# A change to a kernel

A Trainium2 kernel in raw Bass. Each change is traced through the code before it is run; then its result is given, and at the end why.

## The inputs

From the reference program:

~~~python
kernel_name = 'mk_xattn_ffn_d4_seqx_r8_81a8c9'
~~~

The reference program's inputs, by name, type and shape:

~~~text
x: float32 [8, 128, 512]
ctx_4096: float32 [8, 128, 512]
itok_BxS2_0_2047: int32 [8, 128]
mask_1x1xSxS2_ff0: float32 [1, 1, 128, 128]
L0_xattn_Wq: float32 [512, 512]
L0_xattn_Wk: float32 [512, 128]
L0_xattn_Wv: float32 [512, 128]
L0_xattn_Wo: float32 [512, 512]
L0_ffn_gate_t: int32 [1792, 512]
L0_ffn_up_t: int32 [1792, 512]
L0_ffn_down_t: int32 [512, 1792]
L0_ffn_gate_s: float32 [1792]
L0_ffn_up_s: float32 [1792]
L0_ffn_down_s: float32 [512]
L1_xattn_Wq: float32 [512, 4096]
L1_xattn_Wk: float32 [512, 1024]
L1_xattn_Wv: float32 [512, 1024]
L1_xattn_Wo: float32 [4096, 512]
L1_xattn_q_norm_w: float32 [128]
L1_xattn_k_norm_w: float32 [128]
L1_ffn_router_w: float32 [8, 512]
L1_ffn_router_b: float32 [8]
L1_ffn_A: float32 [8, 16, 512]
L1_ffn_Bm: float32 [8, 512, 16]
L2_xattn_Wq: float32 [512, 512]
L2_xattn_Wk: float32 [512, 128]
L2_xattn_Wv: float32 [512, 128]
L2_xattn_Wo: float32 [512, 512]
L2_ffn_W_gate: float32 [512, 8]
L2_ffn_b_gate: float32 [8]
L2_ffn_W_e: float32 [8, 512, 512]
L2_ffn_b_e: float32 [8, 512]
L3_xattn_q_proj_w: float32 [4096, 512]
L3_xattn_k_proj_w: float32 [1024, 512]
L3_xattn_v_proj_w: float32 [1024, 512]
L3_xattn_o_proj_w: float32 [512, 4096]
L3_xattn_q_norm_w: float32 [128]
L3_xattn_k_norm_w: float32 [128]
L3_ffn_base_w: float32 [512, 512]
L3_ffn_base_b: float32 [512]
L3_ffn_A: float32 [64, 512]
L3_ffn_B: float32 [16, 512, 64]
L3_ffn_router_w: float32 [16, 512]
~~~

## The kernel

This version passes the check below. Parts that the changes do not touch are left out, as marked.

~~~python
from contextlib import ExitStack
import numpy as np
import concourse.bass as bass
from concourse import mybir
F32 = mybir.dt.float32
F16 = mybir.dt.float16
BF16 = mybir.dt.bfloat16
I32 = mybir.dt.int32
U32 = mybir.dt.uint32
ALU = mybir.AluOpType
ACT = mybir.ActivationFunctionType
AXX = mybir.AxisListType.X
P = 128
B = 8
S = 128
# ... lines 16 to 19 left out
HPG = 4
ND = 16
# ... lines 22 to 29 left out
UNSCALE = 1.0 / WSCALE
QKV = DC * (HPG * P) + DC * 2 * P
WOUT = HPG * D
MAX_SCALE = 64.0
# ... lines 34 to 42 left out
for _name, _n in (("ident", P), ("max_head", HPG), ("iota", 16), ("gate_s", FC), ("up_s", FC),
# ... lines 44 to 48 left out
def weight_items():
    items, qkv, out = [], 0, 0
    def a(name, i, n, scaled=True):
        nonlocal qkv
        items.append((name, i, n, "qkv", qkv, scaled))
        qkv += 1
    def o(name, i, n, scaled=True):
        nonlocal out
        items.append((name, i, n, "out", out, scaled))
# ... lines 58 to 87 left out
    return items
ITEMS = weight_items()
NUMBER = {(name, i): k for k, (name, i, *_rest) in enumerate(ITEMS)}
PIECES = 4
# ... lines 92 to 98 stand in the diff
def piece_of(k, p):
    w = ITEMS[k][2] // PIECES
    return slice(p * w, (p + 1) * w)
CTX_AT = {0: (1,), 3: (2,), 4: (3,), 6: (4, 5), 7: (6, 7)}
# ... lines 103 to 109 stand in the diff
def ffn0_pieces(v):
    j, q = divmod(v, 4)
    if j + 1 < FP:
        k = NUMBER["w_ffn0", j + 1]
# ... lines 114 to 147 left out
TILES, LATE = (2, 1), (0, 1)
# ... lines 149 to 157 left out
NARROW_LOADS = [{b: NUMBER[item] + 2 for item, b in t.items()} for t in (
# ... lines 159 to 173 left out
def build(nc, ins, out):
    ctx = ExitStack()
    with ctx:
        def sb(name, shape, dt):
            return ctx.enter_context(nc.sbuf_tensor(name, [P] + shape, dt))
        def sem(name):
            return ctx.enter_context(nc.semaphore(name))
# ... lines 181 to 225 left out
        ropek_a, ropek_b = sb("ropek_a", [P], F32), sb("ropek_b", [P], F32)
        posf = sb("posf", [B], F32)
        angle, turns, red = (sb(n, [B, 2, 8], F32) for n in ("angle", "turns", "red"))
# ... lines 229 to 235 stand in the diff
        max_parts = sb("max_parts", [4 * P], F16)
        max_slots = max_parts[:, :].rearrange("p (c s m j h t) -> p s j t m c h", s=4, m=2, j=2, h=HPG, t=2)[:, 3, 0]
        bd_flat = bd_lo[:, :, :].rearrange("p a b -> p (a b)")
# ... lines 239 to 244 left out
        def max_rows(b):
            return q_home[b % 3][96:128, :].rearrange("p (c h t) -> p h c t", c=4, h=HPG)
        q_parts = hid_flat[:, :].bitcast(F16)
        p16 = hid_flat[:, :].bitcast(F16)
        def p_part(part, h, tiles):
            at = part * tiles * HPG * S
            return p16[:, at:at + tiles * HPG * S].rearrange("p (j h t) -> p j h t", j=tiles, h=HPG)[:, :, h, :]
        def p_turned_slot(s, tiles):
            return 0 if tiles == 2 else s % 2 * 2 * HPG * S
        def p_turned_part(s, part, j, tiles):
            at = p_turned_slot(s, tiles) + (part * tiles + j) * HPG * S
            return pT_flat[:, at:at + HPG * S]
        k_parts = squares[:, 0:512].bitcast(F16)
        q_part_slots = q_parts.rearrange("p (c s m d) -> p s m c d", m=2, s=4, d=ND)
# ... lines 259 to 298 left out
        bank = [ctx.enter_context(nc.psum_tensor(f"bank{i}", [P, 512], F32)) for i in range(8)]
        Q, KV, S0, S1, PT0, PT1, O, Y = range(8)
# ... lines 301 to 304 left out
        def gate_unit(v):
            j, ch, hf = v // 4, v // 2 % 2, v % 2
# ... lines 307 to 309 left out
        def s_bank(b, g):
            return bank[(S0, KV, PT0, PT1)[g % 4] if b == 0 else (S0, KV if g < 4 else Q)[g % 2]]
        def o_bank(t):
            return bank[(S1, O, Y)[t % 3]]
        def halves16(q):
            return bank[q][:, :].bitcast(F16)
        def c(name):
            a, b = COLS[name]
            return const[:, a:b]
        ident = c("ident")
        def landed(k, p):
            src = raw[:, k % 2, 0:ITEMS[k][2]]
            if not ITEMS[k][5] and ITEMS[k][0] != "w_ffn0d":
                src = src.bitcast(I32)
            return src[:, piece_of(k, p)], WSCALE if ITEMS[k][5] else 1.0
# ... lines 325 to 327 left out
        x_loaded = [sem(f"x_loaded{i}") for i in range(4)]
        const_loaded, expert_b_loaded, pos_loaded, wgate2_loaded = (
            sem(n) for n in ("const_loaded", "expert_b_loaded", "pos_loaded", "wgate2_loaded"))
        ctx_loaded = [sem(f"ctx_loaded{i}") for i in range(4)]
        first_scaled, first_low = sem("first_scaled"), sem("first_low")
        raw_loaded = [sem(f"raw_loaded{i}") for i in range(2)]
        hi_split, split_done = sem("hi_split"), sem("split_done")
        ctx_hi_split, ctx_split, wgate2_split = sem("ctx_hi_split"), sem("ctx_split"), sem("wgate2_split")
        qkv_used, out_used = sem("qkv_used"), sem("out_used")
        w_comb_ready = sem("w_comb_ready")
        ln_stats = sem("ln_stats")
        ln_aggr, ln_est, ln_act, ln_newton, ln_shift, ln_norm, ln_T, ln_hi, ln_lo = (
            sem(n) for n in ("ln_aggr", "ln_est", "ln_act", "ln_newton", "ln_shift", "ln_norm", "ln_T", "ln_hi", "ln_lo"))
        (w_kvproj, w_qproj, w_sums, w_scores, w_attn, w_out) = (
            sem("w_" + n) for n in ("kvproj", "qproj", "sums", "scores", "attn", "outp"))
        w_sqlo = sem("w_sqlo")
        w_turned_hi, w_turned = sem("w_turned_hi"), sem("w_turned")
        w_kturned = [sem(f"w_kturned{i}") for i in range(2)]
        (w_exp, w_sqq, w_log, w_rms0, w_vhi, w_phi, w_qhi, w_khi, w_ohi) = (
            sem("w_" + n) for n in ("exp", "sqq", "log", "rms0", "vhi", "phi", "qhi", "khi", "ohi"))
        (w_masked, w_rowmax, w_max, w_inv, w_meank, w_meanq, w_newton, w_vlo, w_plo, w_qlo, w_klo, w_olo, w_y) = (
            sem("w_" + n) for n in ("masked", "rowmax", "max", "inv", "meank", "meanq", "newton", "vlo", "plo",
                                    "qlo", "klo", "olo", "y"))
        (nb_projq, nb_proj, nb_maxT, nb_oT, nb_out) = (
            sem("nb_" + n) for n in ("projq", "proj", "maxT", "oT", "outp"))
        nb_qturned, nb_kturned, nb_kzero = sem("nb_qturned"), sem("nb_kturned"), sem("nb_kzero")
        (ng_scores, ng_turned, ng_attn) = (sem("ng_" + n) for n in ("scores", "turned", "attn"))
        (nb_vhi, nb_qhi, nb_khi, nb_ohi, ng_exp) = (
            sem(n) for n in ("nb_vhi", "nb_qhi", "nb_khi", "nb_ohi", "ng_exp"))
        (nb_vlo, nb_rope_q, nb_rope_k, nb_qlo, nb_klo, nb_max_hi, nb_max_lo, nb_max_rows, nb_inv, nb_on, nb_olo,
# ... lines 358 to 363 stand in the diff
        angles, sines = sem("angles"), sem("sines")
        f0_gu, f0_y, f0_silu, f0_hid, f0_split, down_scaled, f0_add = (
            sem("f0_" + n) for n in ("gu", "y", "silu", "hid", "split", "down_scaled", "add"))
        f0_split_hi = sem("f0_split_hi")
        rt_z, rt_copy, rt_step, rt_exp, rt_done = (sem("rt_" + n) for n in ("z", "copy", "step", "exp", "done"))
        mx_mixed, mx_T, mx_hi, mx_lo, mx_y, mx_add, base_b_added = (
            sem("mx_" + n) for n in ("mixed", "T", "hi", "lo", "y", "add", "base_b_added"))
        e_y, e_tmp, e_relu, e_add = (sem("e_" + n) for n in ("y", "tmp", "relu", "add"))
        stored = sem("stored")
        block = ctx.enter_context(nc.Block())
        @block.sync
        def _(sp):
            sp.dma_start(pos[:, :], ins["pos"]).then_inc(pos_loaded, 16)
            def load_x(q):
                sp.dma_start(x[:, 2 * q:2 * q + 2, :], ins["x"][:, 2 * q:2 * q + 2, :]).then_inc(x_loaded[q], 16)
            def load_ctx(h):
                sp.dma_start(ctx_raw[h], ins["ctxT"][h]).then_inc(ctx_loaded[h], 16)
            load_x(0)
            sp.dma_start(raw[:, 0, :], ins["w_qkv0"][0]).then_inc(raw_loaded[0], 16)
            sp.dma_start(const[:, :], ins["const"]).then_inc(const_loaded, 16)
# ... lines 384 to 388 left out
            def load(k, name, i):
# ... lines 390 to 392 left out
                sp.dma_start(dst, ins[name][i]).then_inc(raw_loaded[k % 2], 16)
            def load_item(k):
                name, i = ITEMS[k][0:2]
                if k == 2:
                    sp.wait_ge(first_low, 1)
                if k >= 2:
                    sp.wait_ge(split_done, k - 1)
                load(k, name, i)
            def turn_probs(n, s):
                U = n * UNITS + s
                runs = HPG * TILES[n]
                if U:
                    sp.wait_ge(w_attn, U if n == 0 else max(U - 1, UNITS))
                at = p_turned_slot(s, TILES[n])
                sp.wait_ge(w_phi, U + 1)
                sp.dma_start_transpose(pT_flat[:, at:at + runs * S].rearrange("p (r t) -> p r t", r=runs),
                                       p16[:, 0:runs * S]).then_inc(w_turned_hi, 16)
                at += runs * S
                sp.wait_ge(w_plo, U + 1)
                sp.dma_start_transpose(pT_flat[:, at:at + runs * S].rearrange("p (r t) -> p r t", r=runs),
                                       p16[:, runs * S:2 * runs * S]).then_inc(w_turned, 16)
            def turn_narrow(n, b):
                BB = n * B + b
                if b == 0:
                    sp.wait_ge(n_consts, n + 1)
# ... lines 418 to 423 stand in the diff
            def narrow(n, last):
                for b in range(B):
                    turn_narrow(n, b)
                    if n == 0 and b == 2:
                        sp.wait_ge(ctx_split, B)
                        sp.dma_start(expert_b[:, :, :], ins["expert_b"]).then_inc(expert_b_loaded, 16)
# ... lines 430 to 433 left out
            def turn_keys(n, u):
                U = n * UNITS + u
                runs = 2 * TILES[n]
                sp.wait_ge(w_khi, U + 1)
                sp.wait_ge(w_klo, U + 1)
                if U >= 2:
                    sp.wait_ge(w_scores, U - 1)
                sp.dma_start_transpose(kT[:, u % 2, 0:runs * S].rearrange("p (r t) -> p r t", r=runs),
                                       k16[:, u % 2, 0:runs * P]).then_inc(w_kturned[u % 2], 16)
            for k in range(1, min(NARROW_LOADS[0].values())):
                load_item(k)
                if k == 2:
                    sp.dma_start(wgate2[:, :], ins["wgate2"]).then_inc(wgate2_loaded, 16)
# ... lines 447 to 463 left out
            for b in range(B):
                sp.wait_ge(mx_add, B + b + 1)
                sp.dma_start(out[:, b, :], x[:, b, :]).then_inc(stored, 16)
            sp.wait_ge(stored, 16 * B)
        @block.gpsimd
        def _(pool):
            def ones(n):
# ... lines 471 to 474 left out
                for m in range(2):
                    op = pool.memset(k_part_slots[:, 3, m], MAX_SCALE)
                op.then_inc(nb_kzero, 1)
            def zeros(n):
                if n:
                    pool.wait_ge(ln_T, (4 * n + 1) * B)
                for m in range(2):
                    op = pool.memset(q_part_slots[:, 3, m], 0.0)
                op.then_inc(n_consts, 1)
            def ctx_low(b):
                pool.wait_ge(ctx_hi_split, b + 1)
                pool.tensor_tensor(ctxT_lo[:, :, b * S:(b + 1) * S], expert_b[:, b, :].rearrange("p (c t) -> p c t", c=DC),
                                   ctxT_hi[:, :, b * S:(b + 1) * S], ALU.subtract).then_inc(ctx_split, 1)
            def roped_q(b):
                pool.wait_ge(nb_rope_q, b + 1)
# ... lines 490 to 497 left out
            def q_lo(b):
                pool.wait_ge(nb_qhi, b + 1)
                pool.tensor_tensor(q_part_slots[:, 1], qn[:, :].rearrange("p (m c d) -> p m c d", m=2, d=ND),
                                   q_part_slots[:, 0], ALU.subtract).then_inc(nb_qparts, 1)
            def k_lo(b):
# ... lines 503 to 508 stand in the diff
                if j >= 4:
                    pool.wait_ge(ng_attn, J - 3)
                p32, hi, lo = p_ring(j)
                pool.tensor_tensor(lo, p32, hi, ALU.subtract).then_inc(ng_plo, 1)
            def narrow(n, rope):
                if rope:
                    roped_q(0)
# ... lines 516 to 521 stand in the diff
                    if rope and b == -1 and g in CTX_AT:
                        for t in CTX_AT[g]:
                            ctx_low(t)
                    if j >= 0:
                        probs_lo(n, j)
                    if rope and g == 2 and p < B:
# ... lines 528 to 537 stand in the diff
            pool.wait_ge(raw_loaded[0], 16)
            src, scale = landed(0, 1)
            hi, lo = split_to(0, 1)
            scaled = rope_flat[:, 0:QKV // PIECES]
            pool.tensor_scalar(scaled, src, scale, 1.0, ALU.mult, ALU.mult).then_inc(first_scaled, 1)
            pool.wait_ge(first_scaled, 1)
            pool.wait_ge(hi_split, 2)
            pool.tensor_tensor(lo, scaled, hi, ALU.subtract).then_inc(first_low, 1)
            ctx_low(0)
            pool.wait_ge(const_loaded, 16)
            pool.tensor_copy(ident_16[:, :], ident)
# ... lines 549 to 553 left out
            pool.tensor_tensor(wgate2_lo[:, :], wgate2[:, :], wgate2_hi[:, :], ALU.subtract).then_inc(wgate2_split, 1)
# ... lines 555 to 562 left out
        def _(pe):
# ... lines 564 to 585 left out
            def turn_tile(n, b):
# ... lines 587 to 595 left out
                slot = ln_slot(n, b)
# ... lines 597 to 601 left out
            def narrow(n, name, filler):
# ... lines 603 to 607 left out
                def proj_q(b, chunks):
                    if chunks[0] == 0:
                        pe.wait_ge(ln_lo, 2 * n * 2 * B + b + 1)
                        if b:
                            pe.wait_ge(nb_rope_q if n == 0 else nb_qlo, b)
                        if b >= 3:
                            pe.wait_ge(ng_max, (n * B + b - 1) * G)
                    mm = passes(bank[Q][:, :], [(xnT_hi[:, k, tok(b)], xnT_lo[:, k, tok(b)], wqh[:, k, :], wql[:, k, :])
# ... lines 616 to 618 left out
                def proj_kv(b, chunks=(0, 1, 2, 3)):
                    if n == 0 and chunks[0] == 0:
                        pe.wait_ge(ctx_split, b + 1)
                    if b and chunks[0] == 0:
                        pe.wait_ge(ng_max, (n * B + b - 1) * G + (6 if b == 1 else 4))
                        pe.wait_ge(nb_vlo, n * B + b)
                        if n == 1:
                            pe.wait_ge(nb_klo, b)
                    mm = passes(bank[KV][:, 0:256], [(ctxT_hi[:, k, tok(b)], ctxT_lo[:, k, tok(b)], wkh[:, k, :],
                                                      wkl[:, k, :]) for k in chunks], start=chunks[0] == 0,
                                stop=chunks[-1] == 3)
                    if chunks[-1] == 3:
                        mm.then_inc(nb_proj, 1)
                    if b == B - 1 and chunks[-1] == 3:
                        pe.wait_ge(nb_proj, (n + 1) * B)
                        pe.sem_inc(qkv_used, 1)
                def scores(b, e):
                    BB = n * B + b
                    J = BB * G + e
                    if e == 0:
                        pe.wait_ge(nb_vlo, BB + 1)
                        pe.wait_ge(nb_qturned, 16 * (BB + 1))
                        pe.wait_ge(nb_kturned, 16 * (BB + 1))
                        if b:
                            pe.wait_ge(nb_max_rows, BB)
                            pe.wait_ge(nb_max_rows_act, BB)
                    if n == 1 and b == 0 and e == 2:
                        pe.wait_ge(ln_lo, 4 * n * B + 6)
                    if b == 0 and e >= 4:
                        pe.wait_ge(ng_max, J - 3)
                    elif b:
                        pe.wait_ge(ng_max, J - 1)
                    if 1 <= b < B - 1 and e == 5:
                        pe.wait_ge(nb_rope_q if n == 0 else nb_qlo, b + 2)
                    ch, two = divmod(e, 2)
                    for i in range(2):
                        at = (ch * HPG + 2 * two + i) * P
                        mm = pe.matmul(s_bank(b, e)[:, i * 256:(i + 1) * 256], qst(b)[:, at:at + P],
                                       kst(b)[:, ch].rearrange("p m t -> p (m t)"), start=True, stop=True)
                    mm.then_inc(ng_scores, 1)
                def turn_max(b):
                    pe.wait_ge(nb_max_lo, n * B + b + 1)
                    if b == 0:
                        pe.wait_ge(nb_rope_q if n == 0 else nb_qlo, 2)
                    for to in (S0, Q):
                        for ch in range(4):
                            mm = pe.transpose(halves16(to)[:, ch * P:(ch + 1) * P], max_parts[:, ch * P:(ch + 1) * P],
                                              ident_16[:, :])
                    mm.then_inc(nb_maxT, 1)
                def turned_scores(j):
                    b, g = divmod(j, G)
                    if g == 0:
                        pe.wait_ge(nb_max_rows, n * B + b + 1)
                        pe.wait_ge(nb_max_rows_act, n * B + b + 1)
                    if j >= 2:
                        pe.wait_ge(ng_exp, n * UNITS + j - 1)
                    m, ch = divmod(g, 4)
                    pe.matmul(bank[PT0 + j % 2][:, :], kst(b)[:, ch, m, :], qst(b)[:, ch * 512:(ch + 1) * 512],
                              start=True, stop=True).then_inc(ng_turned, 1)
                def attend(j):
# ... lines 679 to 681 left out
                    if g == 0:
# ... lines 683 to 686 left out
                        if b >= 2:
                            pe.wait_ge(nb_y, BB - 1)
# ... lines 689 to 692 left out
                    for h in range(HPG):
                        at = (g % 4 * HPG + h) * (ND + 1)
                        mm = passes(o_bank(2 * b + g // 4)[:, at:at + ND + 1],
# ... lines 696 to 717 left out
                def early(b):
# ... lines 719 to 722 left out
                    if b == 5 and n == 1:
                        proj_kv(0)
                if n == 0:
# ... lines 726 to 730 left out
                    proj_kv(0)
                else:
                    normed(4, early)
                for j in range(-G, UNITS + 4):
                    b, g = divmod(j, G)
                    f, p = b + 1, b + 2
                    if 0 <= j < UNITS:
# ... lines 738 to 744 stand in the diff
                        proj_q(p, PROJ_Q_AT[g])
                    if n == 0 and b == -1 and g in (1, 3, 4):
                        for t in {1: (2, 3), 3: (4, 5), 4: (6, 7)}[g]:
                            turn_tile(0, t)
# ... lines 749 to 758 stand in the diff
                        out_proj(b - 1, OUT_PROJ_AT[g])
                    if b == B - 1 and g >= 3:
                        turn_tile(4 * n + 1, g - 3)
                    if b == B and g < 3:
# ... lines 763 to 765 left out
            def gate_up(v, parts=(0, 1)):
                j, ch, hf = gate_unit(v)
                slot = ITEMS[NUMBER["w_ffn0", j]][4] % 2
# ... lines 769 to 772 left out
                for part in parts:
                    a = part * 1024 + ch * 512
                    mm = passes(bank[2 * (v % 2) + part][:, :],
                                [(wa_hi[:, slot, a + k * P:a + (k + 1) * P], wa_lo[:, slot, a + k * P:a + (k + 1) * P],
# ... lines 777 to 789 left out
            def ffn0():
                def down_proj(j, b):
                    slot = ITEMS[NUMBER["w_ffn0d", j]][4] % 2
# ... lines 793 to 815 left out
                pe.wait_ge(nb_y, B)
# ... lines 817 to 847 left out
            def wide(n, ln, name, tiles):
                par_a, par_o = ITEMS[NUMBER["w_qkv" + name, 0]][4] % 2, ITEMS[NUMBER["w_out" + name, 0]][4] % 2
                width = tiles * S
                def scores(U, s):
                    pe.wait_ge(w_kturned[s % 2], 16 * (U // 2 + 1))
                    if s >= 1:
                        pe.wait_ge(w_exp, U)
                    half, b = s // 4 % 2, s % 4
                    for h in range(HPG):
                        bk, at = divmod(h * width, 512)
                        q = slice(h * 512 + b * S, h * 512 + (b + 1) * S)
                        mm = passes(bank[S0 + bk][:, at:at + width],
                                    [(qh_hi[:, half, q], qh_lo[:, half, q], kT[:, s % 2, 0:width], kT[:, s % 2, width:2 * width])])
                    mm.then_inc(w_scores, 1)
# ... lines 862 to 1001 left out
            def turn_mixed(n, b, chunks):
# ... lines 1003 to 1005 left out
                for k in range(chunks):
                    at = bank[b % 2 if n == 0 else k // 4]
                    mm = pe.transpose(at[:, k % 4 * P:(k % 4 + 1) * P], mixed[:, b % 2, k * P:(k + 1) * P], ident)
                mm.then_inc(mx_T, 1)
            def ffn1():
                slot = ITEMS[NUMBER["w_ffn1", 0]][4] % 2
# ... lines 1012 to 1027 left out
            def expert(r):
                e, b = ffn2_tile(r)
                slot = ITEMS[NUMBER["w_ffn2", e]][4] % 2
# ... lines 1031 to 1084 left out
            def ffn3():
                slot = ITEMS[NUMBER["w_ffn3a", 0]][4] % 2
# ... lines 1087 to 1136 left out
        def _(act):
            def high(k, p):
                name, index, n, kind, slot, scaled = ITEMS[k]
                if p == 0:
# ... lines 1141 to 1144 left out
                    if slot >= 2:
                        act.wait_ge(qkv_used if kind == "qkv" else out_used, slot - 1)
                src, scale = landed(k, p)
                act.activation(split_to(k, p)[0], src, ACT.Copy, scale=scale).then_inc(hi_split, 1)
            def inverse_roots(n, g):
# ... lines 1150 to 1153 left out
                act.activation(ln_r0[:, lo:hi], ln_log[:, lo:hi], ACT.Exp, scale=-0.5).then_inc(ln_act, 1)
            def tile_high(n, b):
                act.wait_ge(ln_T, n * B + b + 1)
                act.activation(xnT_hi[:, :, b * S:(b + 1) * S],
                               ln_bank(n, b)[:, :].rearrange("p (c t) -> p c t", c=DC), ACT.Copy).then_inc(ln_hi, 1)
            def flow_norm(n, g):
                lo, hi = LN_GROUPS[n][g]
                act.wait_ge(ln_shift, flow_link(n, g) + 1)
                for b in range(lo, hi):
                    if b >= 4:
                        act.wait_ge(ln_T, n * B + b - 3)
                    act.activation(flow_slot[b % 4], x[:, b, :], ACT.Identity, bias=ln_b[:, b:b + 1],
                                   scale=ln_r[:, b:b + 1]).then_inc(ln_norm, 1)
# ... lines 1167 to 1172 left out
            def ctx_high(b):
                act.wait_ge(ctx_loaded[b // 2], 16)
                act.activation(ctxT_hi[:, :, b * S:(b + 1) * S], expert_b[:, b, :].rearrange("p (c t) -> p c t", c=DC),
                               ACT.Copy).then_inc(ctx_hi_split, 1)
            def narrow(n, rope):
                def q_part(b):
                    BB = n * B + b
                    if b:
                        act.wait_ge(nb_qturned, 16 * BB)
                    if rope:
                        act.wait_ge(nb_qn, b + 1)
                        src, scale = qn[:, :], 1.0
# ... lines 1185 to 1191 stand in the diff
                def k_part(b):
                    BB = n * B + b
                    if b:
                        act.wait_ge(nb_kturned, 16 * BB)
                    else:
                        act.wait_ge(nb_kzero, n + 1)
                    if rope:
                        act.wait_ge(nb_kn, b + 1)
                        src, scale = kn[:, 0:P], 1.0
                    else:
                        src, scale = bank[KV][:, 0:P], UNSCALE
                    for slot in (0, 1):
                        op = act.activation(k_part_slots[:, slot], src.rearrange("p (m c d) -> p m c d", m=2, d=ND), ACT.Copy,
                                            scale=scale)
                    op.then_inc(nb_khi, 1)
                def v_part(b):
                    BB = n * B + b
                    act.wait_ge(nb_proj, BB + 1)
                    if rope:
                        act.wait_ge(nb_rope_k, b + 1)
                    if b >= 4:
                        act.wait_ge(ng_attn, (BB - 3) * G)
                    act.activation(vn_hi[:, b % 4, :, 0:ND], bank[KV][:, P:2 * P].rearrange("p (g d) -> p g d", d=ND), ACT.Copy,
                                   scale=UNSCALE).then_inc(nb_vhi, 1)
# ... lines 1216 to 1224 stand in the diff
                    if J == 0:
                        act.wait_ge(ln_T, B)
                    if j >= 4:
# ... lines 1228 to 1232 left out
                def out_hi(b):
# ... lines 1234 to 1236 left out
                    act.activation(oT_hi[:, :], o_bank(2 * b + 1)[:, :], ACT.Copy).then_inc(nb_ohi, 1)
                q_part(0)
                v_part(0)
                k_part(0)
# ... lines 1241 to 1243 left out
                for j in range(-G, UNITS + 4):
                    b, g = divmod(j, G)
                    f, p = b + 1, b + 2
                    if n == 0 and b == -1:
# ... lines 1248 to 1262 left out
                        if g == 5:
                            tile_high(0, 6)
                            tile_high(0, 7)
                            for t in range(4, B):
# ... lines 1267 to 1279 stand in the diff
                        q_part(p)
                    ln = 4 * n + 1
                    if b == B - 1:
# ... lines 1283 to 1292 left out
                    for k, pc in narrow_pieces(n, j):
                        high(k, pc)
# ... lines 1295 to 1300 left out
            def gate(v):
                j, ch, hf = gate_unit(v)
# ... lines 1303 to 1305 left out
                cc = 2 * j + ch
                act.activation(silu[:, v % 2, :], bank[2 * (v % 2)][:, :], ACT.Silu,
                               scale=c("gate_s")[:, cc:cc + 1]).then_inc(f0_silu, 1)
# ... lines 1309 to 1318 left out
            def wide(n, tiles):
                width = tiles * S
                nr = 4 + tiles
                def queries(p):
# ... lines 1323 to 1325 left out
                    act.activation(squares[:, 0:512], q_bank(p)[:, :], ACT.Square, scale=UNSCALE)
                    act.activation(sq_hi, q_bank(p)[:, :], ACT.Square, scale=UNSCALE).then_inc(w_sqq, 1)
                    act.activation(qh_hi[:, p // 4 % 2, p % 4 * 512:(p % 4 + 1) * 512], q_bank(p)[:, :], ACT.Copy,
                                   scale=w_comb[:, n:n + 1]).then_inc(w_qhi, 1)
                def root(chain, lo, hi):
                    act.activation(rms_log[:, lo:hi], rms_a[:, lo:hi], ACT.Ln).then_inc(w_log, 1)
                    act.wait_ge(w_log, n * CHAINS + chain)
                    act.activation(rms_r0[:, lo:hi], rms_log[:, lo:hi], ACT.Exp, scale=-0.5).then_inc(w_rms0, 1)
# ... lines 1334 to 1336 left out
                def keys_hi(u, chain):
# ... lines 1338 to 1341 left out
                    for j in range(tiles):
                        op = act.activation(k16[:, u % 2, j * P:(j + 1) * P], kv_bank(u)[:, 2 * j * P:(2 * j + 1) * P], ACT.Copy,
                                            scale=rms_r[:, (u - 2) % 8, 4 + j:5 + j])
                    op.then_inc(w_khi, 1)
                def keys_of(u):
# ... lines 1347 to 1350 left out
                    act.activation(v_hi[:, u % 4, 0:width].rearrange("p (j s) -> p j s", j=tiles), kv[:, :, P:2 * P],
                                   ACT.Copy, scale=UNSCALE).then_inc(w_vhi, 1)
# ... lines 1353 to 1384 left out
                def step(s):
# ... lines 1386 to 1389 left out
                    def soft():
                        if s < UNITS:
# ... lines 1392 to 1394 left out
                            for h in range(HPG):
                                bk, at = divmod(h * width, 512)
                                if tiles == 2:
                                    src, scale = bank[S0 + bk][:, at:at + width], rms_r[:, ring + h, s % 4:s % 4 + 1]
                                else:
                                    src, scale = masked[:, h * S:(h + 1) * S], 1.0
# ... lines 1401 to 1462 left out
            def router(n, E, low, soft):
                if n == 2:
                    for q in range(2):
                        act.wait_ge(rt_done, B + q + 2)
                        act.activation(down[:, 4 * q:4 * q + 4, 0:low], quad(q)[:, :, E:E + low], ACT.Copy,
                                       scale=0.5 * UNSCALE).then_inc(rt_copy, 1)
# ... lines 1469 to 1475 left out
            def mix(n, chunks):
                for b in range(B):
# ... lines 1478 to 1480 left out
                    for k in range(0, chunks, 4):
                        w = min(4, chunks - k) * P
                        src = bank[b % 2 if n == 0 else k // 4]
# ... lines 1484 to 1532 left out
        def _(dve):
            def low(k, p):
                dve.wait_ge(hi_split, PIECES * k + p + 1)
                src, scale = landed(k, p)
# ... lines 1537 to 1540 left out
            def scale_down(j):
                k = NUMBER["w_ffn0d", j]
                dve.wait_ge(raw_loaded[k % 2], 16 * (k // 2 + 1))
                src = raw[:, k % 2, 0:1024].rearrange("p (c n) -> p c n", c=2)
# ... lines 1545 to 1552 left out
            def tile_stats(b, written, count):
                dve.wait_ge(written, count)
                dve.bn_stats(stats[:, b, :], x[:, b, :]).then_inc(ln_stats, 1)
# ... lines 1556 to 1574 left out
            def norm_tile(n, b):
# ... lines 1576 to 1580 left out
                slot = ln_slot(n, b)
# ... lines 1582 to 1587 left out
            def low_part(n, b):
                dve.wait_ge(ln_hi, n * B + b + 1)
                dve.tensor_tensor(xnT_lo[:, :, b * S:(b + 1) * S], ln_bank(n, b)[:, :].rearrange("p (c t) -> p c t", c=DC),
                                  xnT_hi[:, :, b * S:(b + 1) * S], ALU.subtract).then_inc(ln_lo, 1)
# ... lines 1592 to 1638 left out
            def narrow(n, rope):
                def heads(ap, h):
                    return ap.rearrange("p (h d) -> p h d", h=h)
                def q_part(b):
                    BB = n * B + b
                    if rope:
                        cs, sn = cosw[:, b, :].unsqueeze(1), sinw[:, b, :].unsqueeze(1)
                        dve.wait_ge(nb_projq, BB + 1)
                        if b:
                            dve.wait_ge(nb_qn, b)
                        products(heads(bank[Q][:, :], 32), heads(rope_a, 32), heads(rope_b, 32), cs, sn, 32, nb_rope_q)
                    else:
                        dve.wait_ge(nb_qhi, BB + 1)
                        for m in range(2):
                            op = dve.scalar_tensor_tensor(q_part_slots[:, 1, m], heads(bank[Q][:, m * 256:(m + 1) * 256], 16),
                                                          0.25 * UNSCALE, q_part_slots[:, 0, m], ALU.mult, ALU.subtract)
                        op.then_inc(nb_qlo, 1)
# ... lines 1656 to 1667 left out
                def kv_low(b):
                    BB = n * B + b
                    dve.wait_ge(nb_vhi, BB + 1)
                    if not rope:
                        dve.wait_ge(nb_khi, BB + 1)
                    dve.scalar_tensor_tensor(vn_lo[:, b % 4, :, 0:ND], heads(bank[KV][:, P:2 * P], G), UNSCALE,
                                             vn_hi[:, b % 4, :, 0:ND], ALU.mult, ALU.subtract).then_inc(nb_vlo, 1)
                    if not rope:
                        for m in range(2):
                            op = dve.scalar_tensor_tensor(k_part_slots[:, 2, m], heads(bank[KV][:, m * 64:(m + 1) * 64], 4), UNSCALE,
                                                          k_part_slots[:, 0, m], ALU.mult, ALU.subtract)
                        op.then_inc(nb_klo, 1)
# ... lines 1680 to 1709 stand in the diff
                    BB = n * B + b
                    t = 2 * BB + half
                    dve.wait_ge(ng_attn, BB * G + 4 * half + 4)
# ... lines 1713 to 1719 left out
                def out_lo(b):
                    dve.wait_ge(nb_ohi, n * B + b + 1)
                    dve.tensor_tensor(oT_lo[:, :], o_bank(2 * b + 1)[:, :], oT_hi[:, :], ALU.subtract).then_inc(nb_olo, 1)
                def add(b):
                    BB = n * B + b
# ... lines 1725 to 1731 stand in the diff
                if n == 0:
                    tile_stats(3, x_loaded[1], 16)
                    variances(0, 1)
                    tile_stats(4, x_loaded[2], 16)
                    tile_stats(5, x_loaded[2], 16)
                    variances(0, 2)
                    flow_roots(0, 1)
                kv_low(0)
                for j in range(-G, UNITS + 5):
                    b, g = divmod(j, G)
                    f, p = b + 1, b + 2
                    if n == 0 and b == -1 and g == 0:
                        tile_stats(6, x_loaded[3], 16)
                        tile_stats(7, x_loaded[3], 16)
                        variances(0, 3)
                        flow_roots(0, 2)
                    if g == 0 and b >= 2:
# ... lines 1749 to 1761 stand in the diff
                        if g in (2, 3, 4):
                            low_part(0, 2 * g - 2)
# ... lines 1764 to 1778 stand in the diff
                        if g == 0:
                            variances(ln, 0)
                        if g == 1:
# ... lines 1782 to 1798 left out
                    if b == B and g == 3:
                        low_part(ln, 6)
                        if n == 0:
# ... lines 1802 to 1808 stand in the diff
                norm_tile(ln, 7)
                low_part(ln, 7)
            def hidden(v):
                j, ch, hf = gate_unit(v)
                cc = 2 * j + ch
# ... lines 1814 to 1824 left out
                dve.tensor_copy(hid_hi[:, j % 2, ch, where], hid[:, v % 2, :]).then_inc(f0_split_hi, 1)
                dve.wait_ge(f0_split_hi, v + 1)
                dve.tensor_tensor(hid_lo[:, j % 2, ch, where], hid[:, v % 2, :], hid_hi[:, j % 2, ch, where],
                                  ALU.subtract).then_inc(f0_split, 1)
            def ffn0():
# ... lines 1830 to 1836 left out
                def finish(b):
                    r = (FP - 1) * B + b
                    add(r)
                    tile_stats(b, f0_add, down_link(r) + 1)
# ... lines 1841 to 1872 left out
            def wide(n, tiles, eps):
# ... lines 1874 to 1880 left out
                def values_low(s):
                    kv = kv_bank(s)[:, 0:tiles * 256].rearrange("p (j s) -> p j s", j=tiles)
                    v = (s + 2) % 4
                    dve.scalar_tensor_tensor(v_lo[:, v, 0:width].rearrange("p (j s) -> p j s", j=tiles),
                                             kv[:, :, P:2 * P], UNSCALE,
                                             v_hi[:, v, 0:width].rearrange("p (j s) -> p j s", j=tiles),
                                             ALU.mult, ALU.subtract).then_inc(w_vlo, 1)
                def queries(p):
                    dve.wait_ge(w_sqq, n * UNITS + p + 1)
                    dve.tensor_tensor(sq_lo, squares[:, 0:512], sq_hi, ALU.subtract).then_inc(w_sqlo, 1)
                    dve.wait_ge(w_qhi, n * UNITS + p + 1)
                    piece = slice(p % 4 * 512, (p % 4 + 1) * 512)
                    dve.scalar_tensor_tensor(qh_lo[:, p // 4 % 2, piece], q_bank(p)[:, :], w_comb[:, n:n + 1],
                                             qh_hi[:, p // 4 % 2, piece], ALU.mult, ALU.subtract).then_inc(w_qlo, 1)
# ... lines 1895 to 2104 left out
            def mix(n, E, R, scale):
# ... lines 2106 to 2118 left out
                def mixed_low(b):
                    dve.wait_ge(mx_hi, n * B + b + 1)
                    hi, lo = mixT(n, b)
                    for k in range(0, chunks, 4):
                        w = min(4, chunks - k) * P
                        src = bank[b % 2 if n == 0 else k // 4]
# ... lines 2125 to 2281 left out
~~~

## The check

Each version is built for the chip and then run in the instruction-level simulator with its race detector on. The run must end, and the outputs must be finite and agree with the reference within bounds. A version can fail by a data race, a semaphore race, a deadlock, NaN or inf, wrong values, a read of memory that it has not written, or a refusal by the build. The simulator fills memory that was never written with NaN and refuses most reads of bytes that still belong to an earlier tile.

## Change 1, to the kernel above

~~~diff
--- before.py
+++ after.py
@@ -92,7 +92,8 @@
 SCORES_AT = {2: (0, 1), 3: (2, 3), 4: (4, 5), 5: (6,), 6: (7,)}
 FIRST_SCORES_AT = {2: (0, 1), 3: (2, 3), 4: (4, 5), 5: (6, 7)}
 PROJ_Q_AT = {0: (0,), 1: (1, 2, 3)}
-PROJ_KV_AT = {5: (0,), 6: (1, 2, 3)}
+PROJ_KV_AT = {4: (0,), 5: (1,), 6: (2, 3)}
+FIRST_KV_AT = {5: (0,), 6: (1, 2, 3)}
 OUT_PROJ_AT = {6: (0,), 7: (1, 2, 3)}
 def scores_at(f, g):
     return (SCORES_AT if f else FIRST_SCORES_AT).get(g, ())
@@ -103,7 +104,7 @@
 def narrow_pieces(n, j):
     items = ((NUMBER["w_out0", 0], NUMBER["w_ffn0", 0]) if n == 0 else
              (NUMBER["w_out2", 0], NUMBER["w_ffn2", 0]))
-    for k, at in zip(items, ((-3, -2, -1, 0), (23, 24, 31, 32)) if n == 0 else ((-3, -2, 0, 1), (22, 25, 26, 29))):
+    for k, at in zip(items, ((-3, -2, 5, 6), (21, 22, 29, 30))):
         if j in at:
             return [(k, at.index(j))]
     return []
@@ -229,7 +230,7 @@
         trig = sb("trig", [B, 2, 8], F32)
         cosw, sinw = sb("cosw", [B, ND], F32), sb("sinw", [B, ND], F32)
         inv_total_n = sb("inv_total_n", [2, 16], F32)
-        negmax_n = sb("negmax_n", [32], F32)
+        negmax_n, max_scaled = sb("negmax_n", [32], F32), sb("max_scaled", [32], F32)
         hid = sb("hid", [2, D], F32)
         hid_flat = hid[:, :, :].rearrange("p a b -> p (a b)")
         ident_16 = sb("ident_16", [P], F16)
@@ -358,6 +359,7 @@
          nb_y, ng_max) = (
             sem(n) for n in ("nb_vlo", "nb_rope_q", "nb_rope_k", "nb_qlo", "nb_klo", "nb_max_hi", "nb_max_lo",
                              "nb_max_rows", "nb_inv", "nb_on", "nb_olo", "nb_y", "ng_max"))
+        nb_qcopy = sem("nb_qcopy")
         nb_max_rows_act, k_zero = sem("nb_max_rows_act"), sem("k_zero")
         n_consts, nb_qn, nb_kn, nb_qparts, nb_kparts, ng_plo = (
             sem(n) for n in ("n_consts", "nb_qn", "nb_kn", "nb_qparts", "nb_kparts", "ng_plo"))
@@ -418,6 +420,8 @@
                 if b >= 3:
                     sp.wait_ge(ng_turned, (BB - 2) * G)
                 sp.wait_ge(nb_qparts if n == 0 else nb_qlo, b + 1)
+                if n == 1:
+                    sp.wait_ge(nb_qcopy, b + 1)
                 sp.dma_start_transpose(qst(b).rearrange("p (r t) -> p r t", t=S), q_parts[:, :]).then_inc(nb_qturned, 16)
                 sp.wait_ge(nb_kparts if n == 0 else nb_klo, b + 1)
                 sp.dma_start_transpose(k_home[b % 3].rearrange("p (r t) -> p r t", t=S), k_parts[:, :]).then_inc(nb_kturned, 16)
@@ -503,6 +507,14 @@
                 pool.wait_ge(nb_khi, b + 1)
                 pool.tensor_tensor(k_part_slots[:, 2], kn[:, 0:P].rearrange("p (m c d) -> p m c d", m=2, d=ND),
                                    k_part_slots[:, 0], ALU.subtract).then_inc(nb_kparts, 1)
+            def max_lo(n, b):
+                BB = n * B + b
+                pool.wait_ge(nb_max_hi, BB + 1)
+                src = max_scaled[:, :].rearrange("p (m c h) -> p m c h", m=2, c=4)
+                pool.tensor_tensor(max_slots[:, 1], src, max_slots[:, 0], ALU.subtract).then_inc(nb_max_lo, 1)
+            def q_copy(b):
+                pool.wait_ge(nb_qhi, B + b + 1)
+                pool.tensor_copy(q_part_slots[:, 2], q_part_slots[:, 0]).then_inc(nb_qcopy, 1)
             def probs_lo(n, j):
                 J = n * UNITS + j
                 pool.wait_ge(ng_exp, J + 1)
@@ -516,6 +528,8 @@
                     roped_k(0)
                     q_lo(0)
                     k_lo(0)
+                else:
+                    q_copy(0)
                 for j in range(-G, UNITS):
                     b, g = divmod(j, G)
                     f, p = b + 1, b + 2
@@ -528,10 +542,14 @@
                         roped_q(p)
                     if rope and g == 4 and p < B:
                         q_lo(p)
+                    if g == 5 and f < B:
+                        max_lo(n, f)
                     if rope and g == 5 and p < B:
                         roped_k(p)
                     if rope and g == 7 and p < B:
                         k_lo(p)
+                    if not rope and g == 2 and p < B:
+                        q_copy(p)
             ones(0)
             zeros(0)
             pool.memset(max_parts[:, :], 0.0)
@@ -738,7 +756,8 @@
                         turned_scores(j)
                     if f < B:
                         for e in scores_at(f, g)[:1]:
-                            scores(f, e)
+                            if not (f and e == 0):
+                                scores(f, e)
                     if 2 <= j <= UNITS + 1:
                         attend(j - 2)
                     if g in PROJ_Q_AT and p < B:
@@ -749,10 +768,13 @@
                     if f < B:
                         for e in scores_at(f, g)[1:]:
                             scores(f, e)
-                    if g == (2 if b < B else 2) and b >= 1:
+                    if g == 1 and 1 <= f < B:
+                        scores(f, 0)
+                    if g == 2 and b >= 1:
                         out_T(b - 1)
-                    if g in PROJ_KV_AT and p < B:
-                        proj_kv(p, PROJ_KV_AT[g])
+                    kv_at = PROJ_KV_AT if p > 1 else FIRST_KV_AT
+                    if g in kv_at and p < B:
+                        proj_kv(p, kv_at[g])
                     if g == 7 and f < B:
                         turn_max(f)
                     if g in OUT_PROJ_AT and 1 <= b < B:
@@ -1185,7 +1207,7 @@
                     else:
                         act.wait_ge(nb_projq, BB + 1)
                         src, scale = bank[Q][:, :], 0.25 * UNSCALE
-                    for slot in (0, 2):
+                    for slot in (0, 2) if rope else (0,):
                         op = act.activation(q_part_slots[:, slot], src.rearrange("p (m c d) -> p m c d", m=2, d=ND), ACT.Copy,
                                             scale=scale)
                     op.then_inc(nb_qhi, 1)
@@ -1216,9 +1238,8 @@
                 def spread_max(b):
                     act.wait_ge(nb_maxT, n * B + b + 1)
                     src = halves16(Q)[96:128, 0:512].rearrange("p (c t) -> p c t", c=4)
-                    for h in (2, 3):
-                        op = act.activation(max_rows(b)[:, h], src, ACT.Copy, scale=c("max_head")[96:128, h:h + 1])
-                    op.then_inc(nb_max_rows_act, 1)
+                    act.activation(max_rows(b)[:, 3], src, ACT.Copy,
+                                   scale=c("max_head")[96:128, 3:4]).then_inc(nb_max_rows_act, 1)
                 def soft(j):
                     J = n * UNITS + j
                     act.wait_ge(ng_turned, J + 1)
@@ -1267,13 +1288,16 @@
                                 ctx_high(t)
                     if not rope and g == 2 and p < B:
                         q_part(p)
+                    if g == 7 and p < B:
+                        v_part(p)
+                        if not rope:
+                            k_part(p)
                     if 0 <= j < UNITS:
                         soft(j)
+                    if rope and g == 7 and p < B:
+                        k_part(p)
                     if g == 7 and f < B:
                         spread_max(f)
-                    if g == 7 and p < B:
-                        v_part(p)
-                        k_part(p)
                     if g == (4 if b < B else 3) and b >= 1:
                         out_hi(b - 1)
                     if rope and g == 4 and p < B:
@@ -1680,30 +1704,25 @@
                 def row_max(b, g):
                     BB = n * B + b
                     dve.wait_ge(ng_scores, BB * G + g + 1)
-                    if g == 0 and BB:
-                        dve.wait_ge(nb_max_lo, BB)
                     ch, two = divmod(g, 2)
                     at = ch * HPG + 2 * two
                     dve.tensor_reduce(negmax_n[:, :].rearrange("p (m h) -> p h m", m=2)[:, at:at + 2, :],
                                       s_bank(b, g)[:, :].rearrange("p (i m t) -> p i m t", i=2, m=2), AXX, ALU.max,
                                       negate=True).then_inc(ng_max, 1)
-                def max_halves(b):
+                def max_hi(b):
                     BB = n * B + b
                     dve.wait_ge(ng_max, (BB + 1) * G)
                     if BB:
                         dve.wait_ge(nb_maxT, BB)
+                        dve.wait_ge(nb_max_lo, BB)
                     src = negmax_n[:, :].rearrange("p (m c h) -> p m c h", m=2, c=4)
-                    dve.tensor_scalar(max_slots[:, 0], src, 1 / MAX_SCALE, None, ALU.mult).then_inc(nb_max_hi, 1)
-                    dve.wait_ge(nb_max_hi, BB + 1)
-                    for m in range(2):
-                        op = dve.scalar_tensor_tensor(max_slots[:, 1, m], src[:, m], 1 / MAX_SCALE, max_slots[:, 0, m],
-                                                      ALU.mult, ALU.subtract)
-                    op.then_inc(nb_max_lo, 1)
+                    dve.tensor_scalar(max_slots[:, 0], src, 1 / MAX_SCALE, None, ALU.mult)
+                    dve.tensor_scalar(max_scaled[:, :], negmax_n[:, :], 1 / MAX_SCALE, None, ALU.mult).then_inc(nb_max_hi, 1)
                 def spread_max(b):
                     BB = n * B + b
                     dve.wait_ge(nb_maxT, BB + 1)
                     src = halves16(S0)[96:128, 0:512].rearrange("p (c t) -> p c t", c=4)
-                    for h in (0, 1):
+                    for h in (0, 1, 2):
                         op = dve.tensor_scalar(max_rows(b)[:, h], src, c("max_head")[96:128, h:h + 1], None, ALU.mult)
                     op.then_inc(nb_max_rows, 1)
                 def normalise(b, half):
@@ -1725,7 +1744,8 @@
                     dve.wait_ge(nb_out, BB + 1)
                     dve.scalar_tensor_tensor(x[:, b, :], o_bank(2 * b + 1)[:, :], UNSCALE, x[:, b, :], ALU.mult,
                                              ALU.add).then_inc(nb_y, 1)
-                    tile_stats(b, nb_y, BB + 1)
+                    if b >= 4:
+                        tile_stats(b, nb_y, BB + 1)
                 q_part(0)
                 if rope:
                     k_rope(0)
@@ -1749,13 +1769,13 @@
                         add(b - 2)
                     if g == 1 and b >= 1:
                         normalise(b - 1, 1)
-                    if not rope and g == 3 and p < B:
-                        q_part(p)
                     if f < B:
                         for e in scores_at(f, g):
                             row_max(f, e)
                             if e == G - 1:
-                                max_halves(f)
+                                max_hi(f)
+                    if not rope and g == 3 and p < B:
+                        q_part(p)
                     if n == 0 and b == -1:
                         if g == 1:
                             flow_roots(0, 3)
@@ -1764,15 +1784,19 @@
                             low_part(0, 2 * g - 1)
                     if rope and g == 1 and p < B:
                         q_part(p)
-                    if g == (4 if b < B else 3) and b >= 1:
+                    if g == (5 if b < B - 1 else 4 if b < B else 3) and b >= 1:
                         out_lo(b - 1)
                     if rope and g == 6 and p < B:
                         k_rope(p)
                     if g == 7 and 0 <= b < B:
                         normalise(b, 0)
+                    if g == 7 and 2 <= b < 6:
+                        tile_stats(b - 2, nb_y, n * B + b - 1)
+                    if not rope and g == 6 and p < B:
+                        kv_low(p)
                     if g == 6 and f < B:
                         spread_max(f)
-                    if g == 6 and p < B:
+                    if rope and g == 6 and p < B:
                         kv_low(p)
                     ln = 4 * n + 1
                     if b == B - 1:
@@ -1802,7 +1826,7 @@
                             hidden(0)
                     if g == 4 and b == B:
                         add(b - 1)
-                    for k, pc in narrow_pieces(n, j - 1):
+                    for k, pc in narrow_pieces(n, j - 2):
                         low(k, pc)
                 variances(ln, 3)
                 roots(ln, 3)
~~~

### Trace

1. Hunks in order.
 - PROJ_KV_AT becomes {4:(0), 5:(1), 6:(2,3)}, and FIRST_KV_AT keeps the old timing (PE, bank KV).
 - narrow_pieces: ACT pieces at j = -3,-2,5,6 and 21,22,29,30 for both n.
 - New SBUF `max_scaled` [P,32] F32, and new semaphore nb_qcopy.
 - SP waits for nb_qcopy when n == 1.
 - Pool gets max_lo (slot 1 of max_slots, nb_max_lo) and q_copy (q slot 2), called at g 5 and g 2.
 - PE issues scores(f,0) at g 1 for f >= 1, and proj_kv uses two tables.
 - ACT q_part writes only slot 0 when n == 1; ACT spread_max keeps head 3; v_part and k_part move around soft.
 - DVE: row_max loses a wait, max_halves becomes max_hi, spread_max takes heads 0 to 2, tile_stats of tiles 0 to 3 is deferred, q_part, out_lo and kv_low move, and low pieces run at j-2.

2. KV bank timing. For f >= 1, `(S0, KV if g < 4 else Q)[g % 2]` puts e=1,3 in KV, e=5,7 in Q and even e in S0. proj_kv(p) chunk 0 at g=4 waits `ng_max, (n*B+b-1)*G + 4`, that is row_max(f,3). scores(f,3) is issued at g=3 and row_max(f,3) runs at DVE g=3, so the wait can be met. Does any other start land in KV between g=4 and g=6? scores 4 to 7 use S0 and Q, turned scores PT0/PT1, and attend S1/O/Y. None does. For p=1, f=0 puts e=1 and e=5 in KV. FIRST_KV_AT starts at g=5 with threshold 6, after scores(0,5) at g=4. The earlier KV readers of f are covered by nb_vlo, and by nb_klo when n == 1. Closed.

3. scores(f,0) at g=1. The [:1] loop skips e=0 for f >= 1. `if g == 1 and 1 <= f < B` issues it once for f=1..7, and e=1 follows at g=2. ng_scores still counts in order 0..7. S0 last held the maxima turned at g=7 of the previous b. `pe.wait_ge(nb_max_rows, BB)` covers the DVE reader. The ng_max J-1 wait is long met. For n == 0, nb_kturned(f) needs k_lo(f), Pool g=7 of the previous b, which does not need PE at g=1; for n == 1 it needs DVE kv_low(f), g=6 of the previous b. SP's own wait, ng_turned (BB-2)*G, is met as well. On PE, attend(j-2) and proj_q(p) at g=1 come before the new scores, so DVE normalise(b-1,1) and q_part(p) are fed. Closed.

4. Maximum halves. row_max(f,7) at g=6 (g=5 for f=0), then max_hi waits ng_max (BB+1)*G, nb_maxT BB and nb_max_lo BB. The two tensor_scalars write slot 0 and max_scaled, and only the second increments nb_max_hi. Does one increment cover both? The Trainium skill's PSUM page states that the VectorE queue is strict FIFO, and nothing overtakes. Pool then waits nb_max_hi BB+1 and reads both. The next max_hi waits nb_max_lo BB before overwriting either, and nb_maxT BB protects max_parts from the previous transposes. Slot 1 has that cover through nb_max_hi. Closed.

5. row_max lost `nb_max_lo, BB`. Can row_max(f+1,0) overwrite negmax_n while max_hi(f) reads it? DVE spread_max(f) lies between them and waits nb_maxT BB+1. That follows turn_max, which waits nb_max_lo BB+1, which follows nb_max_hi BB+1 on the second and last reader. At the turn to n=1, BB=8 has the same chain from spread_max(7). Closed by `dve.wait_ge(nb_maxT, BB + 1)`.

6. Legality of max_lo. max_slots[:,1] is p,m,c,h, three free dims, as is the rearranged max_scaled. Pool's q_lo already uses tensor_tensor with p,m,c,d operands. All are SBUF, and max_scaled is written in full by DVE first. max_scaled keeps the (m c h) order of negmax_n. Values are unchanged: scaled F32 minus its F16 high half.

7. Does Pool stall at g=5 form a cycle? Before max_lo(f), Pool has done probs_lo up to g=5. max_hi(f) needs scores(f,7) at PE g=6, issued before attend(j-2), whose unit is g=4. PE turned_scores at g=6 needs exp of g=4. PE g=7 attends unit g=5, already done by Pool, then turn_max. DVE k_rope(p) comes after max_hi and needs proj_kv at PE g=6; roped_k follows max_lo on Pool. No edge returns. For f=0, max_hi and max_lo both sit at g=5, and scores(0,7) is at PE g=5. Closed.

8. ACT order at g=7. n=0: v_part(p) waits nb_proj and nb_rope_k(p), from PE g=6 and DVE g=6 before its spread_max. Then soft(7); k_part(p) waits nb_kn from Pool g=5; then spread_max. Pool g=7 does probs_lo(7) after soft(7), then k_lo after k_part. n=1: DVE kv_low(p) now precedes DVE spread_max(f) and needs ACT v_part and k_part. Those sit before soft(7) and need nb_proj (PE g=6) and nb_kturned of f, already required by scores(f,0). No cycle.

9. q_copy. ACT q_part(n=1) waits nb_qturned 16*BB, writes slot 0 and increments nb_qhi; n=0 left it at 8, so `B + b + 1` is exact. Pool copies to slot 2, and SP waits nb_qcopy b+1. DVE writes slot 1 meanwhile, on disjoint elements. q_copy(0) plus q_copy(p) for p=1..7 gives 8. DVE q_part(p) moved after row_max(f,3): scores(f,2) and (f,3) do not wait for nb_qlo of p; only e=5 at g=4 does. Closed.

10. spread_max head 2 on DVE reads the S0 copy, which turn_max fills as it does Q. Writes start at partition 96, as for heads 0 and 1. turned_scores waits on both semaphores, each still one per b. Closed.

11. Stats. Tiles 0..3 are taken at g=7 of b=2..5 with nb_y n*B+b-1, the add issued at g=0. Tile 4 follows at b=6, g=0, so the ln_stats order is kept, and variances(ln,0) comes at b=7. out_lo at g=5 precedes out_proj at PE g=6 and follows ACT out_hi at g=4. Closed.

12. Weight pieces. Last lows are at DVE j=8 and j=32. SP loads item+2 inside its narrow loop, waiting split_done; the NARROW_LOADS values are left out. A load after turn_narrow(b') holds turn_narrow(b'+1), now needed at PE j=8b'+1. Second item: the old lows ended at 33 (n=0) and 30 (n=1), both requiring b' >= 4, and then j=33 is after 32. First item, n=1: the old low ended at 2, after row_max(1,0) at j=2, so b' >= 1, and need at PE j=9 comes after DVE j=8. First item, n=0: the old end was 1, which would also admit b'=0, and b'=0 would now deadlock. That line is unseen; nothing printed shows b'=0. w_out0 is first used at j=14, after 8.

13. Growth is 128 bytes per partition and one semaphore. Nothing printed fails. The riskiest new access is Pool's read of max_scaled and slot 0, closed by `pool.wait_ge(nb_max_hi, BB + 1)` and the nb_max_lo wait in max_hi. The remaining risk is a hang through the unseen load table. The forecast is a pass.

Verdict before the run: it passes the check (chance of passing: 80 in 100).

### Result

The version passed the check. It also gave the right result on a Trainium2 chip.

## Why change 1 passed

A near version failed with a data race:

~~~text
PsumBankConflict: PSUM bank conflict (core 0): Activation READ(bank2) and the earlier DVE READ(bank2) both use PSUM bank 2, partitions 96-127, and nothing orders them: the earlier instruction is DVE instruction #104 and engine Activation is only synchronized with DVE instructions through #101.
[cut]
~~~

From that version to this one:

~~~diff
--- before.py
+++ after.py
@@ -677,7 +677,10 @@
                 def turn_max(b):
                     pe.wait_ge(nb_max_lo, n * B + b + 1)
-                    for ch in range(4):
-                        mm = pe.transpose(halves16(S0)[:, ch * P:(ch + 1) * P], max_parts[:, ch * P:(ch + 1) * P],
-                                          ident_16[:, :])
+                    if b == 0:
+                        pe.wait_ge(nb_rope_q if n == 0 else nb_qlo, 2)
+                    for to in (S0, Q):
+                        for ch in range(4):
+                            mm = pe.transpose(halves16(to)[:, ch * P:(ch + 1) * P], max_parts[:, ch * P:(ch + 1) * P],
+                                              ident_16[:, :])
                     mm.then_inc(nb_maxT, 1)
                 def turned_scores(j):
@@ -1235,5 +1238,5 @@
                 def spread_max(b):
                     act.wait_ge(nb_maxT, n * B + b + 1)
-                    src = halves16(S0)[96:128, 0:512].rearrange("p (c t) -> p c t", c=4)
+                    src = halves16(Q)[96:128, 0:512].rearrange("p (c t) -> p c t", c=4)
                     act.activation(max_rows(b)[:, 3], src, ACT.Copy,
                                    scale=c("max_head")[96:128, 3:4]).then_inc(nb_max_rows_act, 1)
~~~

The easiest place to break is the sharing of the row-maximum spread. DVE now does heads 0 to 2 and ACT does head 3. Both start once `nb_maxT` is raised, both read partitions 96-127, and nothing orders one against the other.

The near version transposed the maxima only into S0, and both engines read `halves16(S0)[96:128, 0:512]`. Its message names an Activation read and a DVE read of bank2, which is S0. DVE #104 is likely one of the three `tensor_scalar` reads. The PSUM page of the Trainium skill states the rule too: two engines in one bank and quadrant collide, read against read included.

Here `for to in (S0, Q):` makes two copies, and ACT reads `halves16(Q)[96:128, 0:512]`, so the two readers use different banks.

The Q copy must also be safe in time. Scores 5 and 7, for f of 1 or more, are read before `max_hi`, which waits for all eight row maxima and feeds `max_lo`, for which `turn_max` waits. The projected queries of p are read before that: `turn_max` waits for count 2 when b is 0, and scores e=5 waits for `b + 2` later. Afterwards `turned_scores` waits on `nb_max_rows_act` at g=0, ahead of the next `proj_q` on the PE queue.

The trace in hindsight. The forecast was right, but step 10, which should have decided it, noted that `turn_max` fills S0 and Q and that `turned_scores` waits on both semaphores. It never asked whether ACT and DVE read one bank unordered, nor whether Q is free when the transposes write it.

Step 9 is false for f=0: "only e=5 at g=4 does". The guard `1 <= b < B - 1` excludes f=0, where `turn_max` waits for `nb_qlo` 2 instead.

The single increment in step 4 rests on VectorE queue order; the run met no race there.

Step 12 rested on the unprinted load table. The pass settles that no hang arises, so by the trace's own argument the first n=0 load does not follow turn_narrow of 0. The remaining recounts hold: 8, 32, 33, 14 and 128 bytes.

To carry over. When one PSUM result is split between ACT and DVE readers, check that each reads its own bank or its own quadrant of it, or that a wait orders them, and that each copy's bank is free before the write and held until its reader's semaphore is awaited.
